# A change to a kernel

A Trainium2 kernel in Tile. Each change is traced through the code before it is run; then its result is given, and at the end why.

## The inputs

From the reference program:

~~~python
kernel_name = 'mk_conv_seq_d1_conv_nhwc128_f3ea0d'
~~~

The reference program's inputs, by name, type and shape:

~~~text
x: float32 [2, 256, 128, 128]
L0_conv_ln_t_w: float32 [128]
L0_conv_ln_t_b: float32 [128]
L0_conv_t_wi: float32 [384, 128]
L0_conv_t_bi: float32 [384]
L0_conv_t_wo: float32 [128, 128]
L0_conv_t_bo: float32 [128]
L0_conv_ln_f_w: float32 [128]
L0_conv_ln_f_b: float32 [128]
L0_conv_f_wi: float32 [384, 128]
L0_conv_f_bi: float32 [384]
L0_conv_f_wo: float32 [128, 128]
L0_conv_f_bo: float32 [128]
L0_conv_ln_n_w: float32 [128]
L0_conv_ln_n_b: float32 [128]
L0_conv_w1: float32 [512, 128]
L0_conv_b1: float32 [512]
L0_conv_w2: float32 [128, 512]
L0_conv_b2: float32 [128]
~~~

## The kernel

This version passes the check below. Parts that the changes do not touch are left out, as marked.

~~~python
import math
from contextlib import ExitStack
from functools import partial
import concourse.bass as bass
import concourse.tile as tile
from concourse import mybir
from concourse.masks import make_identity
from concourse._compat import with_exitstack
F32 = mybir.dt.float32
BF16 = mybir.dt.bfloat16
I32 = mybir.dt.int32
AF = mybir.ActivationFunctionType
ALU = mybir.AluOpType
AX = mybir.AxisListType
PSUM = bass.MemoryType.PSUM
DRAM = bass.MemoryType.DRAM
P = 128
H = 4
D = 32
BAND = 16
EPS = 1e-5
NEG = -1e38
NT = 4
GA = 8
GB = 16
RUN = 32
TURNED = 4
SAFE = 30.0
LIMIT = 60.0
# ... lines 30 to 35 stand in the diff
def load_constants(ctx, tc, x, t_wiT, t_woT, f_wiT, f_woT, w1T, w2T, cols, rows):
    nc = tc.nc
    B, T, FB, C = x.shape
    k = Consts()
    k.NI = w1T.shape[1] // P
    const = ctx.enter_context(tc.tile_pool(name="const", bufs=1))
# ... lines 42 to 44 left out
    def tokens(g, n, queues):
        for i in range(NT):
            f = i // (T // P) * NT + g
            queues[i % 2].dma_start(k.x0[rows_of(i), :, g : g + n], BoundedPath.of_times(x[0], i, slice(f, f + n)))
# ... lines 49 to 52 left out
    def rows_in(a, b):
        for i in range(a, b):
            sync.dma_start(k.rows[:, i, :], rows[i : i + 1, :].partition_broadcast(P).squeeze(1))
# ... lines 56 to 66 left out
    k.rows = const.tile([P, 3, C], F32, name="rows_sb")
    k.wiT.append(weight(f_wiT, 3 * C, "f_wiT_sb"))
    k.woT.append(weight(f_woT, C, "f_woT_sb"))
# ... lines 70 to 72 left out
    k.ones = const.tile([P, P], F32, name="ones")
    nc.vector.memset(k.ones, 1.0)
# ... lines 75 to 81 left out
def shifted_path(tc, k, x, out):
    nc = tc.nc
    B, T, FB, C = x.shape
    NI = k.NI
    NC_T = T // P
    scale = 1.0 / math.sqrt(D)
    with ExitStack() as ctx:
        gconst = ctx.enter_context(tc.tile_pool(name="gconst", bufs=1))
        xpool = ctx.enter_context(tc.tile_pool(name="gx", bufs=3))
        work = ctx.enter_context(tc.tile_pool(name="gwork", bufs=3))
        small = ctx.enter_context(tc.tile_pool(name="gsmall", bufs=6))
        ps_s = ctx.enter_context(tc.tile_pool(name="gps_s", bufs=2, space=PSUM))
        ps = ctx.enter_context(tc.tile_pool(name="gps", bufs=4, space=PSUM))
# ... lines 95 to 105 left out
        for s in (1, -1):
            nc.gpsimd.affine_select(
                out=mask_f, in_=mask_f, compare_op=ALU.is_ge, fill=NEG, base=BAND,
# ... lines 109 to 111 left out
        for i in (2, 7):
            t = gconst.tile([P, 1], F32, name=f"bqs{i}")
            nc.vector.tensor_scalar_mul(t, k.cols[:, i : i + 1], scale)
            bqs.append(t)
        def col(i):
            return k.cols[:, i : i + 1]
        def norm_transposed(src, w_col, b_col):
# ... lines 119 to 126 left out
            xh = work.tile([P, NT, C], F32, name="xh")
            xp = ps.tile([P, NT * P], F32, name="xp", tag="ps")
            for i in range(NT):
                nc.vector.tensor_scalar(
                    xh[:, i, :], src(i), mv[:, i, 0:1], rstd[:, i : i + 1], ALU.subtract, ALU.mult
                )
                nc.tensor.transpose(xp[:, i * P : (i + 1) * P], xh[:, i, :], k.ident)
            xnT = work.tile([P, NT * P], F32, name="xnT")
            nc.scalar.activation(xnT, xp, AF.Identity, bias=col(b_col), scale=col(w_col))
            return xnT
        def attention(src, dst, which, banks, mask, exp_after):
# ... lines 138 to 140 left out
            qp = ps.tile([P, NT * P], F32, name="qp", tag="ps")
            nc.tensor.matmul(qp, wi[:, 0:C], xnT, start=True, stop=True)
            qT = work.tile([P, NT * P], F32, name="qT")
            nc.scalar.activation(qT, qp, AF.Identity, bias=bqs[which], scale=scale)
            kp = ps.tile([P, NT * P], F32, name="kp", tag="ps")
            nc.tensor.matmul(kp, wi[:, C : 2 * C], xnT, start=True, stop=True)
            kT = work.tile([P, NT * P], F32, name="kT")
            nc.scalar.activation(kT, kp, AF.Identity, bias=col(c0 + 3), scale=1.0)
            vp = ps.tile([P, NT, C], F32, name="vp", tag="ps")
            for i in range(NT):
                nc.tensor.matmul(
                    vp[:, i], xnT[:, i * P : (i + 1) * P], wi[:, 2 * C : 3 * C], start=True, stop=True
                )
            v = work.tile([P, NT, C], F32, name="v")
            nc.vector.tensor_copy(v, vp)
            pT = {}
            for bi, (rows_, _) in enumerate(banks):
                nb = sum(len(ks) for _, _, ks in rows_)
                nr = len(rows_)
                for hp in range(H // 2):
                    sp = ps_s.tile([P, 2, 512], F32, name="sp")
# ... lines 162 to 189 left out
                    for j in range(2):
                        for ri, (_, n, ks) in enumerate(rows_):
                            e = nc.scalar.activation(
                                p[:, j, n * P : (n + len(ks)) * P],
                                sp[:, j, n * P : (n + len(ks)) * P],
                                AF.Exp, bias=nmax[:, j, ri : ri + 1], scale=1.0,
# ... lines 196 to 200 left out
                    if nr == nb:
                        pv = p.rearrange("p j (n k) -> p (j n) k", k=P)
                        nc.gpsimd.tensor_tensor(
                            pv, pv,
                            rsum.rearrange("p j n -> p (j n)").unsqueeze(2).to_broadcast([P, 2 * nb, P]),
                            ALU.mult,
                        )
                    else:
                        for ri, (_, n, ks) in enumerate(rows_):
                            pv = p[:, :, n * P : (n + len(ks)) * P]
                            nc.gpsimd.tensor_tensor(
                                pv, pv, rsum[:, :, ri : ri + 1].to_broadcast([P, 2, len(ks) * P]),
                                ALU.mult,
                            )
                    for j in range(2):
                        tp = ps.tile([P, 512], F32, name="tp", tag="ps")
                        for n in range(nb):
                            nc.tensor.transpose(
                                tp[:, n * P : (n + 1) * P], p[:, j, n * P : (n + 1) * P], k.ident
                            )
                        t = work.tile([P, nb * P], F32, name="pT", tag="pT", bufs=6)
                        if j == 0:
                            nc.vector.tensor_copy(t, tp[:, 0 : nb * P])
                        else:
                            nc.scalar.copy(t, tp[:, 0 : nb * P])
                        pT[bi, 2 * hp + j] = t
            op = ps.tile([P, NT * P], F32, name="op", tag="ps")
            for bi, (_, cols_) in enumerate(banks):
                for c, (ki, n, m, qi) in enumerate(cols_):
                    first = c == 0 or qi >= cols_[c - 1][3] + cols_[c - 1][2]
                    last = c == len(cols_) - 1 or cols_[c + 1][3] >= qi + m
                    for h in range(H):
                        r = slice(h * D, (h + 1) * D)
# ... lines 234 to 237 left out
            oT = work.tile([P, NT * P], F32, name="oT")
            nc.scalar.activation(oT, op, AF.Identity, bias=col(c0 + 4), scale=1.0)
            yp = ps.tile([P, NT, C], F32, name="yp", tag="ps")
            for i in range(NT):
                nc.tensor.matmul(yp[:, i], oT[:, i * P : (i + 1) * P], wo, start=True, stop=True)
            nc.vector.tensor_tensor(dst, yp, dst, ALU.add)
        last_exp = [None]
        last_gelu = [None]
        def order_act(ins, after):
            if after is not None:
# ... lines 248 to 254 left out
        for s in range(seq_per):
            a = s * NC_T
            banks_t.append(([(a, 0, [a]), (a + 1, 1, [a, a + 1])], [(a, 0, 2, a), (a + 1, 2, 1, a + 1)]))
        for b in range(B):
            xv = x[b].rearrange("(o p) f c -> p o f c", p=P)
            x1v = k.x1[b].rearrange("(o p) f c -> p o f c", p=P)
            for f0 in range(0, FB, GA):
# ... lines 262 to 264 left out
                for g in range(0, GA, seq_per):
                    cur = xt[:, g : g + seq_per].rearrange("p f o c -> p (f o) c")
                    rd = work.tile([P, NT, C], F32, name="rd")
                    nc.gpsimd.tensor_tensor(
                        rd, cur, k.rows[:, 0:1, :].to_broadcast([P, NT, C]), ALU.add
# ... lines 270 to 277 left out
        for b in range(B):
            x1v = k.x1[b].rearrange("t f c -> f t c")
            outv = out[b].rearrange("t f c -> f t c")
            for t0 in range(0, T, GB):
# ... lines 282 to 284 left out
                nc.gpsimd.tensor_tensor(
                    x2, xt, k.rows[:, 1:2, :].to_broadcast([P, GB, C]), ALU.add
# ... lines 287 to 293 left out
                for g in range(0, GB, NT):
                    cur = x2[:, g : g + NT, :]
                    xnT = norm_transposed(lambda i: cur[:, i, :], 10, 11)
                    hT = work.tile([P, NI, NT * P], F32, name="hT", bufs=2)
                    for j in range(NI):
                        hp_ = ps.tile([P, NT * P], F32, name="hp", tag="ps")
                        nc.tensor.matmul(hp_, k.w1T[:, j * P : (j + 1) * P], xnT, start=True, stop=True)
                        e = nc.scalar.activation(hT[:, j, :], hp_, AF.Gelu, bias=col(12 + j), scale=1.0)
                        order_act(e, after)
                        last_gelu[0] = e.ins
                    res = work.tile([P, NT, C], F32, name="res")
                    nc.gpsimd.tensor_tensor(
                        res, cur, k.rows[:, 2:3, :].to_broadcast([P, NT, C]), ALU.add
                    )
                    zp = ps.tile([P, NT, C], F32, name="zp", tag="ps")
                    for i in range(NT):
                        for j in range(NI):
                            nc.tensor.matmul(
                                zp[:, i], hT[:, j, i * P : (i + 1) * P], k.w2T[:, j, :],
                                start=(j == 0), stop=(j == NI - 1),
                            )
                    nc.vector.tensor_tensor(res, zp, res, ALU.add)
# ... lines 316 to 321 stand in the diff
    four = None
# ... lines 323 to 328 stand in the diff
    def bias(self):
        pass
    def statistics(self):
        path, vector = self.path, self.path.vector
# ... lines 333 to 338 left out
    def means(self):
        if self.four is None:
            return self.path.small.tile([P, NT, 2], F32, name="mv", bufs=16)
        if self is self.four.groups[0]:
# ... lines 343 to 346 left out
        path, gpsimd = self.path, self.path.gpsimd
# ... lines 348 to 350 left out
    def root_by_scalar(self, to=None):
        path, n = self.path, self.mv.shape[1]
        ln = path.small.tile([P, n], F32, name=f"lnv{n}")
        path.scalar.activation(ln, self.mv[:, :, 1], AF.Ln, bias=path.eps)
        self.root0 = path.small.tile([P, n], F32, name="root0") if to is None else to
        path.scalar.activation(self.root0, ln, AF.Exp, scale=-0.5)
    def root_in_spare(self):
        path = self.path
        self.root_by_scalar(path.ps[path.banks["b2"]][:, BANK - self.mv.shape[1] :])
    def root_in_bank(self):
        path = self.path
        self.root_by_scalar(path.ps[path.banks["b2"]][:, 0 : self.mv.shape[1]])
    def refine(self):
        path, vector, y, n = self.path, self.path.vector, self.root0, self.mv.shape[1]
        t = path.small.tile([P, n], F32, name=f"vy{n}")
        vector.scalar_tensor_tensor(t, self.mv[:, :, 1], EPS, y, ALU.add, ALU.mult)
        vector.scalar_tensor_tensor(t, t, -0.5, y, ALU.mult, ALU.mult)
# ... lines 368 to 371 left out
        vector.scalar_tensor_tensor(self.rstd, t, 1.5, y, ALU.add, ALU.mult)
    def normalize(self):
        path, vector = self.path, self.path.vector
        row = D + 1
        run = 5 * row
        xh = path.work.tile([P, NT * run], F32, name="xh", bufs=2)
        self.xh = xh.rearrange("p (t c w) -> p c t w", t=NT, w=row)[:, 0:H, :, 0:D]
        for i in range(NT):
            a = i == NT - 1
            to = i * run - a * row
            vector.tensor_scalar(
                xh[:, to : to + run].rearrange("p (c w) -> p c w", w=row)[:, :, 0:D], self.src(i, a * D),
                self.mv[:, i, 0:1], self.rstd[:, i : i + 1], ALU.subtract, ALU.mult,
            )
    def turn(self):
        path = self.path
        z = path.work.tile([P, H, P], F32, name="z", bufs=2)
        path.vector.transpose(
            z.rearrange("p c (t q) -> p c t q", q=D), self.xh
        )
        self.turned = path.dram.tile([H, D, NT, P], F32, name="turned")
        for i in range(NT):
            path.sync.dma_start(self.turned[:, :, i, :].rearrange("c a x -> a c x"), z[rows_of(i)])
    def fetch(self):
        path = self.path
        self.xnT = path.work.tile([P, NT * P], F32, name="xnT")
        path.sync.dma_start(self.xnT, self.turned.rearrange("c a i x -> (c a) (i x)"))
    def normalize_flat(self):
        path = self.path
        self.xh = path.work.tile([P, NT, P], F32, name="xh", bufs=2)
        for i in range(NT):
            path.vector.tensor_scalar(
                self.xh[:, i], self.src()[:, i], self.mv[:, i, 0:1], self.rstd[:, i : i + 1], ALU.subtract, ALU.mult
            )
    def turn_by_tensor(self, bank, engine):
        path = self.path
        self.turned = path.bank([P, NT, NT, D], "turn", bank)
# ... lines 409 to 412 left out
        self.xnT = path.work.tile([P, NT * P], F32, name="xnT")
        to = self.xnT.rearrange("p (i t q) -> p t i q", i=NT, q=D)
        (engine.copy if engine is path.scalar else engine.tensor_copy)(to, self.turned)
# ... lines 416 to 439 left out
    def invert(self):
        pass
# ... lines 442 to 447 left out
class Four(Group):
    def __init__(self, path, groups):
        self.path, self.groups = path, groups
# ... lines 451 to 454 left out
        return tile[:, i : i + NT]
    def refine(self):
        super().refine()
        for group in self.groups:
# ... lines 459 to 464 stand in the diff
        self.path.gpsimd.tensor_tensor(
            self.dst(), self.src(), self.path.k.orow[self.which].unsqueeze(1).to_broadcast([P, NT, P]), ALU.add
# ... lines 467 to 478 stand in the diff
        self.keys()
    def take_query(self):
# ... lines 481 to 500 stand in the diff
        path.scalar.activation(ln, self.rp, AF.Ln)
        self.r0 = path.work.tile([P, NT * P], F32, name="r0", bufs=2)
        path.scalar.activation(self.r0, ln, AF.Exp, scale=-1.0)
    def invert_exactly(self):
        self.r0 = None
        self.r = self.path.work.tile([P, NT * P], F32, name="ln", bufs=2)
        self.path.vector.reciprocal(self.r, self.rp)
    def divide(self):
        path, vector = self.path, self.path.vector
        if self.r0 is None:
            self.oT = path.work.tile([P, NT * P], F32, name="oT", bufs=2)
# ... lines 512 to 530 stand in the diff
    return slice(h * D, (h + 1) * D)
def product(path, out, weights, x, start=True, stop=True, turn=0):
    for c in range(P // D):
        path.tensor.matmul(out[rows_of(c)], weights[:, rows_of((c + turn) % NT)], x, start=start, stop=stop)
class OverTime(Attention):
    which = 0
    swapped = (1, 3)
    early, late = (1, 2), (0, 3)
# ... lines 539 to 545 stand in the diff
            )
    def take_values(self):
        path = self.path
# ... lines 549 to 562 stand in the diff
            self.s0[h][e : e + HALF, s, e:], self.kT[r, a + e : a + e + HALF], self.qT[r, a + e : a + 2 * P],
            start=True, stop=True,
        )
    def second_scores(self, h, s, e):
        r, a, q = rows_of(h), (2 * s + 1) * P, P - HALF - e
        self.path.tensor.matmul(
            self.s1[h][e : e + HALF, s, q:], self.kT[r, a + q : a + q + HALF], self.qT[r, a + q : a + P],
            start=True, stop=True,
        )
# ... lines 572 to 580 stand in the diff
            out=blk, in_=blk, compare_op=ALU.is_ge, fill=path.zero, base=base,
            pattern=[[0, 2], [0, H], [1, blk.shape[-1]]], channel_multiplier=-1,
        )
    def mask_first(self):
        self.mask(self.p0[:, :, :, 0:P])
    def mask_second(self):
        self.mask(self.p1[0:HALF, :, :, 0], -HALF)
        self.mask(self.p1[HALF:P, :, :, 0, 0:HALF])
    def add(self, s):
# ... lines 590 to 601 stand in the diff
                path.tensor.matmul(op[r, s, :], v[:, 2 * s, r], self.p0[:, s, h], start=True, stop=False)
            for h in range(H):
                r = rows_of(h)
                path.tensor.matmul(
                    op[r, s, P : 2 * P], v[:, 2 * s + 1, r], self.p1[:, s, h, 0], start=False, stop=True
                )
        self.op = op.rearrange("p s q -> p (s q)")
        self.rp = rp.rearrange("p s n q -> p (s n q)")
# ... lines 610 to 612 left out
""".split()
def time_scores(old, new):
    if new is not None:
        new.first_tiles()
    if old is not None:
        old.second_tiles()
    for kind, h, s, e in TIME_ORDER:
        if kind == "s" and old is not None:
            old.second_scores(int(h), int(s), int(e) * HALF)
        if kind == "f" and new is not None:
            new.first_scores(int(h), int(s), int(e) * HALF)
# ... lines 624 to 632 stand in the diff
                a = i * P + e * (HALF - BAND)
                q = slice(a, a + HALF + BAND)
                for h in heads:
                    r = rows_of(h)
                    path.tensor.matmul(
                        self.sp[h][keys, q], self.kT[r, i * P + e * HALF : i * P + (e + 1) * HALF], self.qT[r, q],
                        start=True, stop=True,
                    )
    def first_function(self):
        path = self.path
        for h in range(H - self.by_vector, H):
            sp = self.sp[h].rearrange("p (i q) -> p i q", i=NT)
            path.vector.scalar_tensor_tensor(
                sp, sp, LIMIT, path.band.unsqueeze(1).to_broadcast([P, NT, P]), ALU.min, ALU.add
# ... lines 647 to 652 stand in the diff
            blk = self.p[:, h]
            for s in (1, -1):
                path.gpsimd.affine_select(
                    out=blk, in_=blk, compare_op=ALU.is_ge, fill=path.zero, base=BAND,
                    pattern=[[0, NT], [-s, P]], channel_multiplier=s,
                )
# ... lines 659 to 674 stand in the diff
                r = rows_of(h)
                path.tensor.matmul(self.op[r, c], self.v[:, i, r], self.p[:, h, i, :], start=True, stop=True)
class FeedForward(Group):
    last = False
    def bias(self):
        path = self.path
        path.gpsimd.tensor_tensor(
            self.dst(), self.src(), path.k.rows[:, 2:3, :].to_broadcast([P, NT, P]), ALU.add
        )
# ... lines 684 to 690 stand in the diff
        for j in js:
            path.scalar.activation(
# ... lines 693 to 698 stand in the diff
        self.hidden((0, 1))
    def first_function(self):
        self.gelus((0, 1))
    def second_half(self):
        self.hidden((2, 3))
    def second_function(self):
        self.gelus((2, 3))
# ... lines 706 to 714 stand in the diff
        if self.last:
            order[:2 * NI] = sorted(order[:2 * NI], key=lambda ij: ij[1] == NI - 1)
        for i, j in order:
            product(
                path, zp[i], self.hT[:, j, i * P : (i + 1) * P], path.k.w2T[:, j, :],
                start=(j == 0), stop=(j == NI - 1),
            )
    def divide(self):
        if self.last:
            for i in range(NT):
                dst = self.dst()[:, i]
                self.path.vector.tensor_tensor(dst, self.zps[i], dst, ALU.add)
# ... lines 727 to 732 stand in the diff
        self.tc, self.engine = tc, engine
    def __getattr__(self, name):
        emit = getattr(self.engine, name)
        def pinned(*args, **kwargs):
            return self.tc.keep_in_program_order(emit(*args, **kwargs))
        return pinned
class BoundedPath:
    def __init__(self, ctx, tc, k):
        self.tc, self.nc, self.k = tc, tc.nc, k
        self.xpool = ctx.enter_context(tc.tile_pool(name="xpool", bufs=3))
        self.work = ctx.enter_context(tc.tile_pool(name="work", bufs=3))
# ... lines 744 to 752 stand in the diff
        self.sync = InOrder(tc, tc.nc.sync)
        k.wf, k.bq, k.wn, k.orow = [], [], [], []
        self.dram = ctx.enter_context(tc.tile_pool(name="turns", bufs=3, space=DRAM))
        self.zero = 0.0
# ... lines 757 to 760 left out
        self.band = once.tile([P, P], F32, name="band")
        tc.nc.gpsimd.memset(self.band, 0.0)
        for s in (1, -1):
            tc.nc.gpsimd.affine_select(
# ... lines 765 to 775 stand in the diff
        sizes = dict(zip(names, shape[1:]))
        return flat.rearrange(f"p ({' '.join(names)}) -> p {' '.join(names)}", **sizes)
    @staticmethod
    def of_times(ap, i, f):
        o = ap.shape[0] // P
        return ap.rearrange("(o t q) f c -> o q t f c", o=o, q=D)[i % o][:, :, f]
    @staticmethod
    def of_bands(ap, a, n):
        return ap[a : a + n].rearrange("t (m q) c -> q (t m) c", q=D)
    def quad(self, held, name, bufs):
        held[name] = self.xpool.tile([P, NT, NT, P], F32, name=name, tag=name, bufs=bufs)
    def input_quad(self, held):
        self.inputs += 1
        if self.inputs % 5 == 0:
            held["x"] = self.k.x0
        else:
            self.quad(held, "x", 4)
    @staticmethod
    def longer(quad, i, a):
        return quad.rearrange("p s t c -> p (s t c)")[:, i * P - a : (i + 1) * P + D - a]
    def groups(self, x, out):
        nc, k = self.nc, self.k
        B, T, FB, C = x.shape
        NC_T = T // P
        for b in range(B):
            for f0 in range(0, FB, GA):
                held = {}
                def load(g, f0=f0, b=b, held=held):
                    if b == f0 == 0:
                        held["x"] = k.x0
                        return
                    if "x" not in held:
                        self.input_quad(held)
                    f = f0 + g // NC_T * NT
                    self.sync.dma_start(held["x"][rows_of(g)], self.of_times(x[b], g, slice(f, f + NT)))
                def store(g, f0=f0, b=b, held=held):
                    for i in range(NT if g % 2 else 0):
                        f = f0 + i // NC_T * NT + g
                        self.sync.dma_start(
                            self.of_times(k.x1[b], i, slice(f - 1, f + 1)), held["res"][rows_of(i), :, g - 1 : g + 1]
                        )
                def part(name, g, i=None, a=0, held=held):
                    if name == "res" and name not in held:
                        self.quad(held, "res", 2)
                    if name == "x" and name not in held:
                        self.input_quad(held)
                    if i is not None:
                        return self.longer(held[name], i * NT + g, a)
                    return held[name][:, :, g]
                for g in range(NT):
                    yield OverTime(self, partial(part, "x", g), partial(part, "res", g), partial(load, g), partial(store, g))
        for b in range(B):
            for r0 in range(0, T, RUN):
                run = []
                for t0 in range(r0, r0 + RUN, GB):
                    held = {}
                    def load(g, t0=t0, b=b, held=held):
                        if g == 0:
                            self.input_quad(held)
                            self.quad(held, "x2", 2 * RUN // GB)
                        self.sync.dma_start(
                            held["x"][rows_of(g)].rearrange("q g t c -> q (g t) c"),
                            self.of_bands(k.x1[b], t0 + NT * g, NT),
                        )
                    def store(g, t0=t0, b=b, held=held):
# ... lines 841 to 844 left out
                        for i in range(NT if (g + 1) % n == 0 else 0):
                            self.sync.dma_start(
                                self.of_bands(out[b], t0 + NT * i + g + 1 - n, n),
                                held["res"][rows_of(i), g + 1 - n : g + 1].rearrange("q g t c -> q (g t) c"),
                            )
                    def store_column(m, t0=t0, b=b, held=held):
                        to = out[b][t0 : t0 + GB].rearrange("(i g) (m q) c -> g m i q c", g=NT, q=D)
                        queue = self.scalar if m % 2 else self.sync
                        queue.dma_start(to[NT - 1, m], held["res"][:, NT - 1, m])
                    self.store_column = store_column
                    def part(name, g, i=None, a=0, held=held):
                        if name == "res" and name not in held:
                            self.quad(held, "res", 2)
                        if i is not None:
                            return self.longer(held[name], g * NT + i, a)
                        return held[name][:, g]
                    run += [(g, part, load, store) for g in range(NT)]
                for g, part, load, _ in run:
                    yield OverBands(self, partial(part, "x", g), partial(part, "x2", g), partial(load, g))
                for g, part, _, store in run:
                    yield FeedForward(self, partial(part, "x2", g), partial(part, "res", g), None, partial(store, g))
    def warm(self, banks):
        for i in banks:
            n = 3 if i in (0, 1, 4, 5) else 2
            bank = self.bank([P, n, P], "warm", i)
            self.tensor.matmul(
                bank, self.k.ones, self.k.ident.unsqueeze(1).to_broadcast([P, n, P]), start=True, stop=True
            )
    def fold(self, a, engine):
# ... lines 874 to 876 left out
        engine.tensor_scalar(wf[:, 0:C], k.wiT[a][:, 0:C], col, 1.0 / math.sqrt(D), ALU.mult, ALU.mult)
        engine.tensor_scalar(wf[:, C : 3 * C], k.wiT[a][:, C : 3 * C], col, None, ALU.mult)
        k.wf.append(wf)
    def fold_products(self, a, bank):
        k, C = self.k, P
        self.bp = bank[:, 0:2]
# ... lines 883 to 887 left out
    def fold_bias(self, a):
        k = self.k
        bq = self.once.tile([P, 1], F32, name=f"bq{a}")
        self.vector.tensor_scalar(
            bq, self.bp[:, 0:1], k.cols[:, 5 * a + 2 : 5 * a + 3], 1.0 / math.sqrt(D), ALU.add, ALU.mult
        )
        k.bq.append(bq)
# ... lines 895 to 898 left out
    def fold_row(self, a):
# ... lines 900 to 903 left out
        self.gpsimd.tensor_scalar(row, k.ones, self.bv, None, ALU.mult)
        k.orow.append(row)
    def fold_output(self, bank):
        self.op = self.halves(bank)[:, 0]
        for a in range(2):
            self.tensor.matmul(self.op[:, a], self.k.orow[a], self.k.woT[a], start=True, stop=True)
    def add_rows(self):
        self.vector.tensor_tensor(self.orow, self.op, self.k.rows[:, 0:2, :], ALU.add)
    def fold_back(self, a, engine):
        k = self.k
        wn = self.once.tile([P, P], F32, name=f"wn{a}")
        engine.tensor_scalar(wn, k.woT[a], -1.0, None, ALU.mult)
        k.wn.append(wn)
    def halves(self, bank):
        return bank.rearrange("p (u a q) -> p u a q", u=2, q=P)
    def square_keys(self):
        k, C = self.k, P
        self.squares = self.halves(self.ps[self.banks["b1"]])
# ... lines 922 to 929 left out
    def square_queries(self):
        k, C = self.k, P
        self.gq = [self.halves(self.ps[self.banks["a2"]])[:, 1, 0], self.squares[:, 1, 1]]
# ... lines 933 to 942 left out
    def test(self, a):
        k, vector, C = self.k, self.vector, P
        gk, gq = self.gs[:, 0, a], self.gs[:, 1, a]
        vector.tensor_tensor(gk, gq, gk, ALU.mult)
        for h in range(H):
            r = rows_of(h)
            vector.tensor_reduce(self.tests[r, 3 * a : 3 * a + 1], gk[r, r], AX.X, ALU.add)
        waste = self.small.tile([P, P], F32, name="waste", bufs=1)
        for j, w in ((1, k.wf[a][:, 2 * C : 3 * C]), (2, k.woT[a])):
# ... lines 952 to 958 stand in the diff
            vector.tensor_scalar(
                ok[:, 3 * a : 3 * a + 1], tp[:, 3 * a : 3 * a + 1], SAFE * SAFE / (C * (C + 1)), None, ALU.is_le
            )
            vector.tensor_scalar(
                ok[:, 3 * a + 1 : 3 * a + 3], tp[:, 3 * a + 1 : 3 * a + 3], LARGE, None, ALU.is_le
# ... lines 964 to 968 left out
    def fold_hidden(self, bank):
        k = self.k
        b1p = self.ps[bank][:, BANK - k.NI :]
# ... lines 972 to 977 left out
    def fold_first(self, half):
# ... lines 979 to 981 left out
        c = slice(half * n, (half + 1) * n)
        self.gpsimd.tensor_scalar(k.w1f[:, c], k.w1T[:, c], k.cols[:, 10:11], None, ALU.mult)
    def start(self, groups):
        first, second, third, fourth, fifth = groups[:5]
        b = self.banks
# ... lines 987 to 995 left out
        self.fold_products(0, self.ps[0])
# ... lines 997 to 1001 left out
        Attention.place = dict(qp=2, kp=3, vp0=6, vp1=7)
# ... lines 1003 to 1017 left out
        self.fold_products(1, self.ps[7])
        self.fold_bias(1)
        self.vector.memset(self.k.rows[:, 0, 0:1], 0.0)
        self.k.early_rows()
        self.k.load_w1T()
        Attention.place = dict(qp=b["b3"], kp=b["b1"], vp0=b["b0"], vp1=b["b2"])
# ... lines 1024 to 1039 left out
    def hand_banks_on(self):
        b = self.banks
        self.banks = dict(
            a1=b["b3"], a2=b["a2"], b0=b["a0"], b3=b["a3"], a0=b["a1"], a3=b["b1"], b1=b["b0"], b2=b["b2"]
        )
    def run(self, x, out):
        groups = list(self.groups(x, out))
        def do(n, *names):
            if 0 <= n < len(groups):
                for name in names:
                    getattr(groups[n], name)()
        def at(n, kind):
            return 0 <= n < len(groups) and isinstance(groups[n], kind)
        def do_at(n, kind, *names):
            if at(n, kind):
                do(n, *names)
        run0 = [i for i in range(len(groups)) if at(i, OverBands)][: RUN // NT]
        times = range(3 * NT, run0[-1] + 1)
# ... lines 1058 to 1060 left out
        early = [i for i in range(3, len(groups)) if at(i, FeedForward) and at(i - 3, OverBands)]
        def statistics_of_feed(n):
            if n + 5 in early:
                do(n + 5, "statistics")
            if at(n + 4, FeedForward) and n + 4 not in early:
                do(n + 4, "statistics", "root")
# ... lines 1067 to 1069 left out
        for n in range(len(groups) + 2):
            feeds = [at(n - 2 + i, FeedForward) for i in range(5)]
            bands = [at(n - 2 + i, OverBands) for i in range(5)]
            turn = feeds[2] and bands[1]
            old, new = (groups[i] if at(i, OverTime) else None for i in (n, n + 1))
            if bands[2] and feeds[1]:
# ... lines 1076 to 1081 stand in the diff
            if 2 < n < 6:
                do(n + 6, "statistics")
            if n + 2 * NT in times:
                do(n + 2 * NT, "statistics")
            if old is not None or new is not None:
                time_scores(old, new)
                b = self.banks
                Attention.place = dict(yp=b["b0"], rp=b["b3"], op=b["a1"], qp=b["a2"], kp=b["b1"], vp0=b["b0"], vp1=b["b2"])
            else:
                Attention.place = {}
            if old is not None:
# ... lines 1093 to 1095 left out
                if n < 2:
                    self.vector.memset(groups[2 * NT].src()[n * HALF :, 0, 0:1], 0.0)
                    do(2 * NT + 2 * n, "load")
                    do(2 * NT + 2 * n + 1, "load")
                if n == 0:
                    do(5, "statistics")
                    self.fold_output(self.ps[b["b3"]])
                    self.fold_hidden(b["b3"])
                    self.add_rows()
                if n == run0[0] - 1:
                    self.square_queries()
                do(n - 2, "output")
            if new is not None:
                new.first_weights(new.early[:1])
            if old is not None:
# ... lines 1111 to 1114 left out
            if new is not None:
# ... lines 1116 to 1123 left out
            if n == run0[0] - 1:
                self.take_squares()
            if turn:
                do(n, "second_half", "second_function")
            if n == 2:
                do(12, "load")
                do(13, "load")
            if n + 3 >= TURNED:
                do_at(n + 3, OverTime, "fetch")
            do_at(n + 2, (OverBands, FeedForward), "fetch")
# ... lines 1134 to 1137 left out
            for i in {0: (), 1: (), 2: (14, 15), 3: (16, 17)}.get(n, (n + 14,)):
                do(i, "load")
            do_at(n + 3, (OverBands, FeedForward), "normalize", "turn")
            if n != 1:
                do_at(n + 4, OverTime, "normalize", "turn")
            if old is not None:
                do(n - 2, "finish")
            if n == 0:
                do(6, "statistics")
                do(7, "statistics")
            if n in (3, 5):
                sets[n // 2].refine()
            if n + 2 * NT in fours:
# ... lines 1151 to 1156 stand in the diff
            do(n - 1, "invert_exactly" if turn else "invert")
            if new is not None:
                new.first_weights(new.late)
            if bands[2] or turn:
                do(n - 2, "output", "finish")
            if n == len(groups):
                self.bounded = self.nc.values_load(self.flag[0:1, 0:1], min_val=0, max_val=1)
            do(n - 1, "divide")
            if n == 1:
                do(5, "normalize", "turn")
            if n == 2:
                do(8, "statistics")
            if bands[2] or turn:
                statistics_of_feed(n)
            if not turn:
                do(n, "second_half", "second_function")
            if n in run0:
                do(n, "bias")
            if not bands[2] and old is None:
                do_at(n, FeedForward, "bias")
                do_at(n + A, OverBands, "bias")
                if at(n - 1, FeedForward) and at(n - 2, OverBands):
                    do_at(n + A - 1, OverBands, "statistics", "root")
                if not turn:
                    do_at(n + A, OverBands, "statistics", "root")
# ... lines 1182 to 1188 stand in the diff
            if n in run0[3:5]:
                self.fold_first(n - run0[3])
            for i in range(2):
                if n == ff[i]:
                    self.test(i)
            if n == ff[3]:
                self.verdict()
            do_at(n, OverTime, "bias")
            if new is not None:
                new.mask_first()
            if not bands[2] and not turn and old is None:
# ... lines 1200 to 1205 stand in the diff
    with ExitStack() as ctx:
        path = BoundedPath(ctx, tc, k)
        path.run(x, out)
        return path.bounded
@with_exitstack
def conv_seq_kernel(
# ... lines 1212 to 1221 left out
    rows: bass.AP,
    out: bass.AP,
):
    k = load_constants(ctx, tc, x, t_wiT, t_woT, f_wiT, f_woT, w1T, w2T, cols, rows)
# ... lines 1226 to 1228 left out
def kernel(**inputs):
# ... lines 1230 to 1233 left out
    C = a["x"].shape[-1]
# ... lines 1235 to 1238 left out
    arrays = {
# ... lines 1240 to 1247 left out
        "rows": np.stack([a["t_bo"], a["f_bo"], a["b2"]]),
# ... lines 1249 to 1251 left out
    args = [
        nc.dram_tensor(k, v.shape, mybir.dt.from_np(v.dtype), kind="ExternalInput").ap()
        for k, v in arrays.items()
    ]
    args.append(nc.dram_tensor("out", a["x"].shape, F32, kind="ExternalOutput").ap())
# ... lines 1257 to 1260 left out
~~~

## The check

Each version is built for the chip and then run in the instruction-level simulator with its race detector on. The run must end, and the outputs must be finite and agree with the reference within bounds. A version can fail by a data race, a semaphore race, a deadlock, NaN or inf, wrong values, a read of memory that it has not written, or a refusal by the build. The simulator fills memory that was never written with NaN and refuses most reads of bytes that still belong to an earlier tile. Tile gives a tile its slot at its first write; tiles of one tag take their slots in the order in which the code first writes them, while other ready work may be reordered; a deadlock over slots is found when the kernel is built.

## Change 1, to the kernel above

~~~diff
--- before.py
+++ after.py
@@ -30,6 +30,7 @@
 BANK = 512
 HALF = P // 2
 LARGE = 1e20
+EDGE = HALF - BAND
 EXP_SET = "natural_log_exp_and_others"
 class Consts:
     pass
@@ -316,6 +317,8 @@
                     nc.sync.dma_start(outv[:, t0 + g : t0 + g + NT, :], res)
 def by_rows(t):
     return t.rearrange("p (t i q) -> p i t q", i=NT, q=D)
+def in_tiles(t):
+    return t.rearrange("p (i q) -> p i q", i=NT)
 def by_tile(t):
     return t.rearrange("p (i t q) -> p i t q", i=NT, q=D)
 class Group:
@@ -323,6 +326,19 @@
     def __init__(self, path, src, dst, before=None, store=None):
         self.path, self.src, self.dst = path, src, dst
         self.before, self.store = before, store
+        self.taken = {}
+    def take(self, name, shape, i=None):
+        free = self.path.free
+        if i is None:
+            i = free[0]
+        if i in free:
+            free.remove(i)
+        self.taken[name] = i
+        return self.path.bank(shape, name, i)
+    def give(self, *names):
+        for name in names:
+            if name in self.taken:
+                self.path.release(self.taken.pop(name))
     def load(self):
         if self.before is not None:
             self.before()
@@ -459,6 +475,7 @@
             group.rstd = self.part(self.rstd, group)
 class Attention(Group):
     which = None
+    split = False
     swapped = ()
     place = {}
     def bias(self):
@@ -467,12 +484,12 @@
         )
     def queries(self):
         path = self.path
-        self.qp = path.bank([P, NT * P], "qp", self.place.get("qp", path.held.pop("qp", None)))
+        self.qp = self.take("qp", [P, NT * P], self.place.get("qp"))
         product(path, self.qp, path.k.wf[self.which][:, 0:P], self.xnT)
     def keys(self):
         path = self.path
         wf = path.k.wf[self.which]
-        self.kp = path.bank([P, NT * P], "kp", self.place.get("kp"))
+        self.kp = self.take("kp", [P, NT * P], self.place.get("kp"))
         product(path, self.kp, wf[:, P : 2 * P], self.xnT)
     def queries_keys(self):
         self.queries()
@@ -481,20 +498,23 @@
         path = self.path
         self.qT = path.work.tile([P, NT * P], F32, name="qT")
         path.scalar.activation(self.qT, self.qp, AF.Identity, bias=path.k.bq[self.which], scale=1.0)
+        self.give("qp")
     def take_key(self):
         path = self.path
         self.kT = path.work.tile([P, NT * P], F32, name="kT")
         path.scalar.copy(self.kT, self.kp)
+        self.give("kp")
     def values(self):
         path = self.path
         wv = path.k.wf[self.which][:, 2 * P : 3 * P]
-        self.vp = path.bank([P, NT, P], "vp", self.place.get("vp"))
+        self.vp = self.take("vp", [P, NT, P], self.place.get("vp"))
         for i in range(NT):
             product(path, self.vp[:, i], self.xnT[:, i * P : (i + 1) * P], wv, turn=2 if i in self.swapped else 0)
     def take_values(self):
         path = self.path
         self.v = path.work.tile([P, NT, P], F32, name="v", bufs=4)
         path.scalar.copy(self.v, self.vp)
+        self.give("vp")
     def invert(self):
         path = self.path
         ln = path.work.tile([P, NT * P], F32, name="ln", bufs=2)
@@ -512,19 +532,29 @@
             u = path.work.tile([P, NT * P], F32, name="u", bufs=2)
             vector.tensor_tensor(by_rows(u), by_tile(self.op), by_tile(self.r), ALU.mult)
             vector.tensor_scalar(self.oT, u, -1.0, None, ALU.mult)
+            self.give("rp", "op")
             return
-        vector.tensor_tensor(self.rp, self.rp, self.r0, ALU.mult)
+        self.multiply()
         u = path.work.tile([P, NT * P], F32, name="u", bufs=2)
         vector.scalar_tensor_tensor(u, self.rp, 2.0, self.r0, ALU.subtract, ALU.mult)
         self.oT = path.work.tile([P, NT * P], F32, name="oT", bufs=2)
         vector.tensor_tensor(by_rows(self.oT), by_tile(self.op), by_tile(u), ALU.mult)
+        if not self.split:
+            self.give("rp", "op")
+    def multiply(self):
+        self.path.vector.tensor_tensor(self.rp, self.rp, self.r0, ALU.mult)
+    def give_sums(self):
+        self.give("rp")
+    def give_values(self):
+        self.give("op")
     def output(self):
         path = self.path
-        self.yp = path.bank([P, NT, P], "yp", self.place.get("yp", path.held.pop("yp", None)))
+        self.yp = self.take("yp", [P, NT, P], self.place.get("yp"))
         for i in range(NT):
             product(path, self.yp[:, i], self.oT[:, i * P : (i + 1) * P], path.k.wn[self.which])
     def finish(self):
         self.path.vector.tensor_tensor(self.dst(), self.yp, self.dst(), ALU.add)
+        self.give("yp")
         if self.store is not None:
             self.store()
 def rows_of(h):
@@ -539,7 +569,7 @@
     def values(self):
         path = self.path
         wv = path.k.wf[self.which][:, 2 * P : 3 * P]
-        self.vp = [path.bank([P, 2, P], "vp", self.place.get(f"vp{s}")) for s in range(2)]
+        self.vp = [self.take(f"vp{s}", [P, 2, P], self.place.get(f"vp{s}")) for s in range(2)]
         for i in range(NT):
             product(
                 path, self.vp[i // 2][:, i % 2], self.xnT[:, i * P : (i + 1) * P], wv, turn=2 if i in self.swapped else 0
@@ -549,14 +579,15 @@
         self.v = path.work.tile([P, NT, P], F32, name="v", bufs=4)
         for s in range(2):
             path.scalar.copy(self.v[:, 2 * s : 2 * s + 2], self.vp[s])
+            self.give(f"vp{s}")
     def first_tiles(self):
         path = self.path
         self.p0 = path.work.tile([P, 2, H, 2 * P], F32, name="p0", tag="p", bufs=3)
-        self.s0 = {h: path.bank([P, 2, 2 * P], "sp", path.banks[f"a{h}"]) for h in range(H)}
+        self.s0 = {h: self.take(f"s0{h}", [P, 2, 2 * P], path.banks[f"a{h}"]) for h in range(H)}
     def second_tiles(self):
         path = self.path
         self.p1 = path.work.tile([P, 2, H, 2, P], F32, name="p1", tag="h", bufs=2)
-        self.s1 = {h: path.bank([P, 2, P], "sp", path.banks[f"b{h}"]) for h in range(H)}
+        self.s1 = {h: self.take(f"s1{h}", [P, 2, P], path.banks[f"b{h}"]) for h in range(H)}
     def first_scores(self, h, s, e):
         r, a = rows_of(h), 2 * s * P
         self.path.tensor.matmul(
@@ -572,9 +603,11 @@
     def first_weights(self, heads):
         for h in heads:
             self.path.scalar.activation(self.p0[:, :, h], self.s0[h], AF.Exp)
+            self.give(f"s0{h}")
     def second_weights(self, heads):
         for h in heads:
             self.path.scalar.activation(self.p1[:, :, h, 0], self.s1[h], AF.Exp)
+            self.give(f"s1{h}")
     def mask(self, blk, base=0):
         path = self.path
         path.gpsimd.affine_select(
@@ -590,12 +623,12 @@
         self.path.gpsimd.tensor_tensor(self.p1[:, s, :, 1], self.p1[:, s, :, 0], self.p0[:, s, :, P : 2 * P], ALU.add)
     def weigh(self):
         path, v = self.path, self.v
-        rp = path.bank([P, 2, 2, P], "rp", self.place.get("rp"))
+        rp = self.take("rp", [P, 2, 2, P], self.place.get("rp"))
         for n in range(2):
             for h in range(H):
                 w = self.p1[:, :, h, 1] if n else self.p0[:, :, h, 0:P]
                 path.tensor.matmul(rp[rows_of(h), :, n], path.k.ones[:, 0:D], w, start=True, stop=True)
-        op = path.bank([P, 2, 2 * P], "op", self.place.get("op"))
+        op = self.take("op", [P, 2, 2 * P], self.place.get("op"))
         for s in range(2):
             for h in range(H):
                 r = rows_of(h)
@@ -624,9 +657,10 @@
 class OverBands(Attention):
     which = 1
     by_vector = 1
+    split = False
     def scores(self, heads):
         path = self.path
-        self.sp = {h: path.bank([P, NT * P], "sp") for h in heads}
+        self.sp = {h: self.take(f"sp{h}", [P, NT * P]) for h in heads}
         for i in range(NT):
             for e in range(2):
                 keys = slice(e * HALF, (e + 1) * HALF)
@@ -647,6 +681,7 @@
             )
         for h in range(H):
             path.scalar.activation(self.p[:, h].rearrange("p i q -> p (i q)"), self.sp[h], AF.Exp)
+            self.give(f"sp{h}")
     def first_mask(self):
         path = self.path
         for h in range(H - self.by_vector):
@@ -659,16 +694,51 @@
     def first_half(self):
         self.p = self.path.work.tile([P, H, NT, P], F32, name="pf", tag="p", bufs=3)
         self.scores(range(H))
+    def outer_sums(self):
+        self.split = True
+        self.rp = self.take("rp", [P, NT * P])
+        self.lower = self.take("lower", [P, NT * EDGE])
+        for h in range(H):
+            self.sums_of(h, in_tiles(self.rp)[:, :, 0:EDGE], slice(0, EDGE), slice(0, HALF))
+            self.sums_of(h, in_tiles(self.lower), slice(P - EDGE, P), slice(HALF, P))
+    def middle_sums(self):
+        q = slice(EDGE, P - EDGE)
+        for h in range(H):
+            self.sums_of(h, in_tiles(self.rp)[:, :, q], q, slice(0, P))
+    def sums_of(self, h, to, q, rows):
+        self.path.tensor.matmul(
+            to[rows_of(h)], self.path.k.ones[rows, 0:D], self.p[rows, h, :, q],
+            start=True, stop=True, skip_group_check=True,
+        )
+    def invert(self):
+        if not self.split:
+            return super().invert()
+        path = self.path
+        ln = path.work.tile([P, NT * P], F32, name="ln", bufs=2)
+        path.scalar.activation(in_tiles(ln)[:, :, 0 : P - EDGE], in_tiles(self.rp)[:, :, 0 : P - EDGE], AF.Ln)
+        path.scalar.activation(in_tiles(ln)[:, :, P - EDGE : P], in_tiles(self.lower), AF.Ln)
+        self.r0 = path.work.tile([P, NT * P], F32, name="r0", bufs=2)
+        path.scalar.activation(self.r0, ln, AF.Exp, scale=-1.0)
+    def multiply(self):
+        if not self.split:
+            return super().multiply()
+        vector, rp, r0 = self.path.vector, in_tiles(self.rp), in_tiles(self.r0)
+        q, low = slice(0, P - EDGE), slice(P - EDGE, P)
+        vector.tensor_tensor(rp[:, :, low], in_tiles(self.lower), r0[:, :, low], ALU.mult)
+        self.give("lower")
+        vector.tensor_tensor(rp[:, :, q], rp[:, :, q], r0[:, :, q], ALU.mult)
     def weigh(self):
         path = self.path
-        path.held = {"yp": path.turn_of_bank()}
-        self.rp = path.bank([P, NT * P], "rp")
-        for h in range(H):
-            path.tensor.matmul(
-                self.rp[rows_of(h), :], path.k.ones[:, 0:D], self.p[:, h].rearrange("p i q -> p (i q)"),
-                start=True, stop=True,
-            )
-        self.op = path.bank([P, NT * P], "op")
+        if self.split:
+            self.middle_sums()
+        else:
+            self.rp = self.take("rp", [P, NT * P])
+            for h in range(H):
+                path.tensor.matmul(
+                    self.rp[rows_of(h), :], path.k.ones[:, 0:D], self.p[:, h].rearrange("p i q -> p (i q)"),
+                    start=True, stop=True,
+                )
+        self.op = self.take("op", [P, NT * P])
         for i in range(NT):
             c = slice(i * P, (i + 1) * P)
             for h in range(H):
@@ -684,7 +754,7 @@
     def hidden(self, js):
         path = self.path
         for j in js:
-            self.hp[j] = path.bank([P, NT * P], "hp")
+            self.hp[j] = self.take(f"hp{j}", [P, NT * P])
             product(path, self.hp[j], path.k.w1f[:, j * P : (j + 1) * P], self.xnT)
     def gelus(self, js):
         path = self.path
@@ -693,6 +763,7 @@
                 by_rows(self.hT[:, j, :]), by_tile(self.hp[j]), AF.Gelu,
                 bias=path.k.b1[:, j : j + 1], scale=1.0,
             )
+            self.give(f"hp{j}")
     def first_half(self):
         self.hp = {}
         self.hT = self.path.work.tile([P, self.path.k.NI, NT * P], F32, name="hT", tag="h", bufs=2)
@@ -706,9 +777,9 @@
     def weigh(self):
         path, NI = self.path, self.path.k.NI
         if self.last:
-            zp = [path.bank([P, P], "zp") for i in range(NT)]
+            zp = [self.take(f"zp{i}", [P, P]) for i in range(NT)]
         else:
-            self.zp = path.bank([P, NT, P], "zp")
+            self.zp = self.take("zp", [P, NT, P])
             zp = [self.zp[:, i] for i in range(NT)]
         self.zps = zp
         order = [(i, j) for i in range(NT) for j in range(NI)]
@@ -727,6 +798,7 @@
                 self.path.store_column(i)
         else:
             self.path.vector.tensor_tensor(self.dst(), self.zp, self.dst(), ALU.add)
+            self.give("zp")
         self.store()
 class InOrder:
     def __init__(self, tc, engine):
@@ -744,9 +816,8 @@
         self.small = ctx.enter_context(tc.tile_pool(name="small", bufs=6))
         ps = ctx.enter_context(tc.tile_pool(name="ps", bufs=1, space=PSUM))
         self.ps = [ps.tile([P, BANK], F32, name=f"bank{i}", tag=f"bank{i}") for i in range(8)]
-        self.next_bank = 0
+        self.free = list(range(8))
         self.inputs = 0
-        self.held = {}
         self.banks = dict(zip(("a1", "a2", "b0", "b3", "a0", "a3", "b1", "b2"), range(8)))
         self.tensor, self.vector = InOrder(tc, tc.nc.tensor), InOrder(tc, tc.nc.vector)
         self.scalar, self.gpsimd = InOrder(tc, tc.nc.scalar), InOrder(tc, tc.nc.gpsimd)
@@ -765,11 +836,12 @@
                 out=self.band, in_=self.band, compare_op=ALU.is_ge, fill=-1e30, base=BAND,
                 pattern=[[-s, P]], channel_multiplier=s,
             )
-    def turn_of_bank(self):
-        i, self.next_bank = self.next_bank, (self.next_bank + 1) % 8
-        return i
-    def bank(self, shape, name, i=None):
-        flat = self.ps[self.turn_of_bank() if i is None else i][:, 0 : math.prod(shape[1:])]
+    def release(self, i):
+        if i in self.free:
+            self.free.remove(i)
+        self.free.append(i)
+    def bank(self, shape, name, i):
+        flat = self.ps[i][:, 0 : math.prod(shape[1:])]
         if len(shape) == 2:
             return flat
         names = "abc"[: len(shape) - 1]
@@ -952,7 +1024,7 @@
             self.scalar.activation(waste, w, AF.Square, accum_out=self.tests[:, 3 * a + j : 3 * a + j + 1])
     def verdict(self):
         vector, C = self.vector, P
-        tp = self.bank([P, 6], "tp")
+        tp = self.bank([P, 6], "tp", self.free[0])
         self.tensor.matmul(tp, self.k.ones, self.tests, start=True, stop=True)
         ok = self.once.tile([P, 6], F32, name="ok")
         for a in range(2):
@@ -1076,6 +1148,8 @@
                 self.scalar.preload_act_table_set(EXP_SET)
             if n + 4 in early:
                 do(n + 4, "root")
+            if n == run0[0]:
+                self.free.sort(key=lambda i: i == self.banks["b2"])
             do(n, "first_half", "first_function", "first_mask")
             if n == 0:
                 do(3, "normalize_flat")
@@ -1151,6 +1225,8 @@
                 fours[n + 2 * NT].refine()
             if not bands[2] and not turn:
                 statistics_of_feed(n)
+            if bands[1] and bands[2]:
+                do(n - 1, "outer_sums")
             if bands[2] and bands[3]:
                 do(n + 1, "queries", "take_query")
             do(n - 1, "weigh")
@@ -1182,7 +1258,9 @@
             do_at(n + 2, OverTime, "queries_keys", "take_query", "take_key")
             if bands[2] and bands[3]:
                 do(n + 1, "keys", "take_key")
+                do_at(n - 1, OverBands, "give_sums")
             else:
+                do_at(n - 1, OverBands, "give_sums", "give_values")
                 do_at(n + 1, OverBands, "queries_keys", "take_query", "take_key")
             if n == run0[0] - 2:
                 self.square_keys()
@@ -1200,6 +1278,7 @@
                 do(n - 2, "output", "finish")
             do_at(n + 2, OverTime, "values", "take_values")
             do_at(n + 1, OverBands, "values", "take_values")
+            do_at(n - 1, OverBands, "give_values")
             if old is not None or new is not None:
                 self.hand_banks_on()
 def bounded_path(tc, k, x, out):
~~~

### Trace

1. The diff, in order:
 - `EDGE = HALF - BAND` = 64-16 = 48; `in_tiles` views 512 columns as 4 tiles.
 - `Group.take/give` and `self.taken`: PSUM bank ownership through `path.free`.
 - `Attention`: qp, kp, vp, yp move to take/give; `multiply`, `give_sums`, `give_values` are added.
 - `OverTime`: s0, s1, vp0/1, rp, op take and give.
 - `OverBands`: sp takes; new `outer_sums`, `middle_sums`, `sums_of`, split `invert` and `multiply`, new bank `lower` [128,192].
 - `FeedForward`: hp, zp take and give.
 - `BoundedPath`: `free` replaces `next_bank` and `held`; `release` is added; `verdict` uses `free[0]`.
 - Schedule: a sort of `free` at `run0[0]`, a call of `outer_sums`, and the gives.

2. Names first. `self.taken` is set in `Group.__init__`. `Four.__init__` does not set it, but its printed methods (`refine`, the roots) never call `take` or `give`. `path.free` is set in `BoundedPath.__init__`, before any group exists. The printed users of `held.pop` and `turn_of_bank` are all replaced, and `bank` now gets an index in every printed call.

3. Do two live values share a bank during the time phase? Banks are placed there. In trip n, `first_tiles` takes a0..a3 and `second_tiles` b0..b3. The `yp=b0` take by n-2 follows the second scores; where `second_weights` runs is left out. `rp=b3` and `op=a1` of n-1 are taken at `weigh`, after `first_weights(new.early[:1])` has read head 1. qp=a2 and kp=b1 are read by `take_query`/`take_key`, then given. These are the placements of the earlier version; the list only records them. After a trip s0 (early and late), s1, yp, rp, op, qp, kp, vp0 and vp1 are all given, so eight banks are free. `release` removes before appending, so no duplicate arises.

4. Entry to the bands, N = `run0[0]`. At N-1 the band group takes qp and kp by place, and vp from `free[0]`, each given after its copy. At N the sort puts `banks["b2"]` last: [f0..f6,b2]. sp takes f0..f3 and gives them back: [f4,f5,f6,b2,f0..f3]. The query takes and gives f4. `weigh` of the time group, with `place = {}`, takes f5 and f6. The printed `yp` of n-2 then takes b2. Could that overwrite a root still needed? `fours[n + 2 * NT].refine()` is emitted before `weigh`, hence before that output. The lines choosing the root method are left out, but the sort and this position agree.

5. Steady band trip, list [0..7]. sp takes 0-3, gives: [4,5,6,7,0,1,2,3]. `outer_sums` of n-1: rp=4, lower=5. Query 6 out and back: [7,0,1,2,3,6]. op=7. yp=0 out and back: [1,2,3,6,0]. `multiply` gives lower: [1,2,3,6,0,5]. Key 1 out and back; `give_sums` returns 4; values 2 out and back; `give_values` returns 7: [3,6,0,5,1,4,2,7]. Eight free again, and never empty. `free[0]` cannot fail here.

6. Last band L and the turn. At L `bands[1] and bands[2]` holds, so L-1 is split; the else branch gives both its banks. At L+1 `bands[2]` is false, so L is not split: `weigh` takes rp and op, `invert_exactly` reads the whole `rp`, and the early return of `divide` gives both. FeedForward holds hp pairs only until the Gelu, and zp until `divide`. The last group takes four zp banks out of eight. This holds for the second run too.

7. Are the split sums right? Queries 0:48 reach keys up to 47+16=63, rows 0:64. Queries 80:128 reach keys from 64, rows 64:128, into `lower`. Queries 48:80 use all 128 rows. Together they cover 48+32+48=128 columns. p outside the band is zero, by `affine_select` for heads 0-2 and by the -1e30 band for head 3.

8. Are the matmul operands legal? `ones[rows, 0:D]` and `p[rows, h, :, q]` start at partition 0 or 64 with K=64 in `outer_sums` and at partition 0 with K=128 in `middle_sums`; the output starts at 32h with 192 or 128 columns, below 512. The Trainium skill's PSUM page says two row tiles must not write one bank at the same time. Row tile 0 writes rp and row tile 64 writes `lower`, different banks. `middle_sums` into rp uses the full height. That closes the conflict.

9. `has_written`: each new matmul is start and stop, with disjoint columns, and accumulates nothing. By the PSUM page a start clears bits and not data, so `middle_sums` leaves the outer columns readable.

10. Split reads before writes: `invert` reads rp columns 0:80 of each tile, all written by outer and middle sums, and all 192 of `lower`. The Ln outputs fill 80+48=128 columns per tile. `multiply` writes rp columns 80:128 from `lower` before `scalar_tensor_tensor` reads rp whole. Each vector instruction has one PSUM tensor and one SBUF tensor, within the page's limit, and writes fp32.

11. Stale contents: scores leave corners of sp unwritten, and Exp reads them. Could raw sums in `lower` make inf? By step 5 the next sp banks are 3,6,0,5: heads 0-2 get old head 3 scores, query and yp, and head 3 gets `lower`. Head 3 is the one with `min` LIMIT plus the -1e30 band, so its Exp gives 0. The first band trip inherits time-phase data in the other heads; a large finite result there is overwritten by the zero fill before use.

12. Deadlock: the compute engines (and sync) are pinned in emission order, and every new consumer is emitted after its producer. `outer_sums` of n-1 follows the mask of n-1 by one trip. Tag p has 3 slots with two band tiles live. No cycle appears. Banks are eight persistent tiles, so Tile orders every reuse by tracked accesses.

13. The riskiest access is the reuse of freed banks by sp, above all the raw sums in `lower`; the FIFO order of step 5 hands it to the clipped head. Left-out lines around start-up and the root choice keep some doubt. No fault was found, so a pass is forecast.

Verdict before the run: it passes the check (chance of passing: 83 in 100).

### Result

The version passed the check. It also gave the right result on a Trainium2 chip.

## Why change 1 passed

A near version read memory that it had not written, or went out of bounds:

~~~text
RuntimeError: Attempt to read data for psum tensor bank7_115 (id: 8) accessed memory that's partially uninitialized
~~~

From that version to this one:

~~~diff
--- before.py
+++ after.py
@@ -1149,4 +1149,6 @@
             if n + 4 in early:
                 do(n + 4, "root")
+            if n == run0[0]:
+                self.free.sort(key=lambda i: i == self.banks["b2"])
             do(n, "first_half", "first_function", "first_mask")
             if n == 0:
~~~

The weak point is the corner reads of `sp`. Each half of the keys gets 80 of 128 query columns per tile, yet Exp (for head 3, first `scalar_tensor_tensor`) reads all 512 columns. The code therefore needs every bank an `sp` takes to have been filled before.

`b2` is index 7 and `hand_banks_on` keeps it there. Its printed time-phase tenants, `s1` and `vp1` at `[P, 2, P]`, cover columns 0:256; the roots add a few. The other indices rotate through `b0`, which receives a full `yp`, or, for `a2`, hold a full `qp`.

The sort puts 7 last, so the four `sp` at `run0[0]` miss it. After the query and the time group's `rp` and `op`, `yp` takes 7 and writes all 512 columns. By the printed lines the list then reaches f2, f3, f4, b2 for the next trip's `sp`, so the bank is filled one trip before its first use there.

Without the sort the message names `bank7_115` as "partially uninitialized". It names no instruction; the reader is likely Exp or the head 3 minimum on a corner in columns 256:512. The rule is the checker's refusal of a read of memory that was not written, shown by the message.

The trace in hindsight. The deciding facts sit in two steps that are never joined: step 4 finds that "`yp` of n-2 then takes b2", and step 11 that "scores leave corners of sp unwritten". Step 4 tested the sort only against a live root, resting partly on left-out lines. Step 11 asked only about stale large values and never whether bank 7 had been written beyond column 255. So the forecast lacked the closing reason for the main risk. The bank counts of steps 5 and 6 hold on recount. The result settles step 13's doubt about start-up and root lines for this run.

To carry over. When fixed PSUM placement becomes a free list, and a consumer reads columns its producer skips, check for each bank the widest earlier write before its first such use.
